# A change to a kernel

A Trainium2 kernel in raw Bass. Each change is traced through the code before it is run; then its result is given, and at the end why.

## The inputs

From the reference program:

~~~python
kernel_name = 'mk_adaln_d2_jaxref_r8_d8c63c'
~~~

The reference program's inputs, by name, type and shape:

~~~text
L0_attn_x: float32 [16, 256, 128]
L0_attn_Wattn: float32 [128, 384]
L0_attn_battn: float32 [384]
L0_attn_Wproj: float32 [128, 128]
L0_attn_bproj: float32 [128]
L0_attn_embk: float32 [128, 8]
L0_attn_embv: float32 [128, 8]
L0_ffn_gate_w: float32 [128, 8]
L0_ffn_c_fc: float32 [8, 128, 512]
L0_ffn_fc_bias: float32 [8, 1, 512]
L0_ffn_c_proj: float32 [8, 512, 128]
L0_ffn_proj_bias: float32 [8, 1, 128]
L0_c: float32 [16, 128]
L0_wmod: float32 [128, 768]
L1_attn_wq: float32 [128, 128]
L1_attn_bq: float32 [128]
L1_attn_wk: float32 [128, 128]
L1_attn_bk: float32 [128]
L1_attn_wv: float32 [128, 128]
L1_attn_bv: float32 [128]
L1_attn_wo: float32 [128, 128]
L1_attn_bo: float32 [128]
L1_attn_wi1: float32 [64, 128]
L1_attn_bi1: float32 [64]
L1_attn_wi2: float32 [1, 64]
L1_attn_bi2: float32 [1]
L1_ffn_Wr: float32 [128, 8]
L1_ffn_br: float32 [8]
L1_ffn_Wi: float32 [8, 128, 512]
L1_ffn_bi: float32 [8, 512]
L1_ffn_Wg: float32 [8, 128, 512]
L1_ffn_bg: float32 [8, 512]
L1_ffn_Wo: float32 [8, 512, 128]
L1_ffn_bo: float32 [8, 128]
L1_ffn_gamma: float32 [8, 128]
L1_ffn_beta: float32 [8, 128]
L1_c: float32 [16, 128]
L1_wmod: float32 [128, 768]
~~~

## The kernel

This version passes the check below. Parts that the changes do not touch are left out, as marked.

~~~python
from contextlib import ExitStack
import concourse.bass as bass
from concourse import mybir
ALU = mybir.AluOpType
ACT = mybir.ActivationFunctionType
AX = mybir.AxisListType
F32 = mybir.dt.float32
I32 = mybir.dt.int32
U32 = mybir.dt.uint32
BF16 = mybir.dt.bfloat16
P = 128
B, T, C, H = 16, 256, 128, 16
HD = C // H
NTOK = B * T
NT = NTOK // P
CH = 512
NCH = NTOK // CH
# ... lines 18 to 22 left out
TB = 8
TILES = T // TB
HALVES = 2 * B
E = 8
def view(ap, offset, dims):
    return bass.AP(ap.tensor, ap.offset + offset, [list(ap.ap[0])] + dims)
def wait(eng, sem, value):
    if isinstance(value, int) and value <= 0:
        return
    eng.wait_ge(sem, value)
def phase_semaphore(nc, k, name):
    sem = nc.alloc_semaphore(name)
    k.semaphores.append(sem)
    return sem
# ... lines 37 to 41 left out
class Chain:
    def __init__(self, eng, sem):
        self.eng, self.sem, self.n = eng, sem, 0
    def __call__(self, ins):
        self.n += 1
        ins.then_inc(self.sem, 1)
        self.eng.wait_ge(self.sem, self.n)
def norm_phase(nc, k, name, layer, beside, r):
    with ExitStack() as ctx:
        def sb(n, s, dt=F32):
            return ctx.enter_context(nc.sbuf_tensor(n + name, s, dt))
        def sem(n):
            return phase_semaphore(nc, k, n + name)
# ... lines 55 to 61 left out
        back, h_ready, rows_turned, ident_copied = sem("back"), sem("h_ready"), sem("rows_turned"), sem("ident_copied")
        block = ctx.enter_context(nc.Block())
        beside(block)
        def chunk(c):
            return 0 <= c < NCH
# ... lines 67 to 142 left out
def spread(sp, a, b, paced=None):
# ... lines 144 to 160 left out
def open_phase(nc, d, k, a):
    with ExitStack() as ctx:
        def sb(n, s, dt=F32):
            return ctx.enter_context(nc.sbuf_tensor(n, s, dt))
        def sem(n):
            return phase_semaphore(nc, k, n)
# ... lines 167 to 188 left out
        x_in = [sem(f"x_in{i}") for i in range(NCH)]
# ... lines 190 to 192 left out
        pool_step, dve_step = sem("pool_step0"), sem("dve_step0")
# ... lines 194 to 197 left out
        rstd_ready, shift_ready, norm_done, back, h_ready = (sem(n) for n in ("rstd_ready0", "shift_ready0", "norm_done0", "back0", "h_ready0"))
# ... lines 199 to 203 left out
        block = ctx.enter_context(nc.Block())
# ... lines 205 to 255 left out
        def _(pool):
# ... lines 257 to 308 left out
            for r in range(P // HD):
                step(pool.affine_select(out=m, in_=m, compare_op=ALU.not_equal, fill=1.0, base=-HD * r,
                                        pattern=[[0, 4], [-1, HD]], channel_multiplier=1))
# ... lines 312 to 504 left out
def rel_attention_phase(nc, k, a):
    with ExitStack() as ctx:
        def sb(n, s, dt=F32):
            return ctx.enter_context(nc.sbuf_tensor(n, s, dt))
        def sem(n):
            return phase_semaphore(nc, k, n)
# ... lines 511 to 519 left out
        gates, wproj = sb("gates0", [P, 2, 2, C]), sb("wproj_b0", [P, 2, C])
# ... lines 521 to 529 left out
        inv_copied, y_ready, projd, added = (sem(n) for n in ("inv_copied", "y_ready", "projd", "added"))
        wproj_ready, x_biased, stats_ready = (sem(n) for n in ("wproj_ready", "x_biased", "stats_ready_x"))
        gates_in = [sem(f"gates_in0{i}") for i in range(2)]
        summed, inv_ready, inv_spread, inv_turned = (sem(n) for n in ("summed", "inv_ready", "inv_spread", "inv_turned"))
        folded = sem("folded")
        block = ctx.enter_context(nc.Block())
        PAIRS = NP * B
        STEPS = PAIRS + NP + 1
        def exists(m):
            return 0 <= m < PAIRS
# ... lines 540 to 567 left out
        def _(sp):
            def gate_rows(b):
                wait(sp, wproj_ready, b - 1)
                wait(sp, x_biased, b - 1)
                sp.dma_start(gates[:, b % 2, :, :], bass.AP(k.gate_dram.tensor, 6 * C * b, [[0, P], [1, 2 * C]])).then_inc(gates_in[b % 2], 16)
            spread(sp, a, 1)
            sp.wait_ge(a.gates_out, 32)
            for b in range(2, B):
                if b % 2 == 0:
                    sp.wait_ge(a.q_out[b // 2], 16)
                sp.wait_ge(a.rel_ready, b - 1)
                gate_rows(b - 2)
                spread(sp, a, b, score)
            gate_rows(B - 2)
            gate_rows(B - 1)
        @block.gpsimd
        def _(pool):
# ... lines 585 to 597 left out
            def gate_weights(b):
# ... lines 599 to 601 left out
                xs = k.x[:, 2 * b:2 * b + 2, :]
# ... lines 603 to 630 left out
        def _(pe):
            def scores(m):
# ... lines 633 to 646 left out
                for s in range(2):
                    for hp in range(2):
                        for i in range(4):
                            for z in range(2):
                                tile = 4 * (2 * j + s) + i
                                near = slice(max(0, TB * tile - NREL), TB * (tile + 1))
                                at = T + TB * z - TB * tile
# ... lines 654 to 758 left out
        def _(dve):
# ... lines 760 to 780 left out
            def add(b):
                dve.wait_ge(projd, b + 1)
                dve.wait_ge(x_biased, b + 1)
                xs = k.x[:, 2 * b:2 * b + 2, :]
# ... lines 785 to 843 left out
KEPT = max(1, int(T * 0.3))
HALF, QUARTER = KEPT // 2, KEPT // 4
assert KEPT == 4 * QUARTER
def sparse_loads(sp, d, a):
# ... lines 848 to 855 left out
    sp.dma_start(a.bi2[:, :], bass.AP(d["L1_attn_bi2"].tensor, 0, [[0, P], [1, 1]]),
                 allow_slow_non_contiguous=True).then_inc(a.w_in, 16)
    for i, name in enumerate(("bk", "bv")):
        sp.dma_start(a.bkv[:, i * C:(i + 1) * C],
# ... lines 860 to 865 stand in the diff
            return ctx.enter_context(nc.sbuf_tensor(n, s, dt))
        def sem(n):
            return phase_semaphore(nc, k, n)
# ... lines 869 to 875 stand in the diff
        moments = k.moments
        std, rstd, shift = sb("std1", [P, NT]), sb("rstd1", [P, NT]), sb("shift1", [P, NT])
# ... lines 878 to 889 left out
        part = ctx.enter_context(nc.psum_tensor("ps_part1", [P, 2, 4, C], F32))
        part_ready, both_ready, gated, added = sem("part_ready"), sem("both_ready"), sem("gated_m"), sem("added0")
# ... lines 892 to 899 stand in the diff
        block = ctx.enter_context(nc.Block())
# ... lines 901 to 934 stand in the diff
                pe.wait_ge(norm_done, n + 1)
                wait(pe, h_ready, n)
                for j in range(4):
                    m = pe.transpose(ps_out[:, j * P:(j + 1) * P], normed[:, n % 2, j * P:(j + 1) * P], k.ident[:, :])
                m.then_inc(back, 1)
            def hidden(n):
                pe.wait_ge(h_ready, n + 1)
# ... lines 942 to 964 left out
            pe.transpose(ps_kv[:, 0, 0:C // 2], a.wi1_rows[:, :], k.ident[0:C // 2, 0:C // 2]).then_inc(w_turned, 1)
            for i in range(STEPS):
                if i == 2:
                    pe.wait_ge(w_copied, 3)
                    pe.wait_ge(wi2_ready, 1)
# ... lines 970 to 975 left out
                if chunk(i - 1):
                    to_columns(i - 1)
                if chunk(i - 2):
                    columns(i - 2)
# ... lines 980 to 986 stand in the diff
                    act.activation(part[:, n % 2, j, :], got[:, 0, t, :], ACT.Copy, scale=r.weight[:, t:t + 1]).then_inc(part_ready, 1)
            def deviation(n):
# ... lines 989 to 991 left out
            def normalize(n):
                act.wait_ge(shift_ready, n + 1)
                wait(act, back, n - 1)
# ... lines 995 to 999 left out
            def modulate(n):
                act.wait_ge(back, n + 1)
# ... lines 1002 to 1006 left out
                m.then_inc(h_ready, 1)
# ... lines 1008 to 1019 left out
            act.wait_ge(w_turned, 1)
            act.activation(w_T[:, :], ps_q[:, 0:3 * C], ACT.Copy).then_inc(w_copied, 1)
            act.activation(a.wo_T[:, :], ps_q[:, 3 * C:4 * C], ACT.Copy).then_inc(w_copied, 1)
            act.activation(wi1_T[:, :], ps_kv[:, 0, 0:C // 2], ACT.Copy).then_inc(w_copied, 1)
            weigh(0)
            act.wait_ge(bq_ready, 1)
            for i in range(STEPS):
# ... lines 1027 to 1036 left out
                if chunk(i - 2):
                    importance(i - 2)
                if chunk(i - 1):
                    modulate(i - 1)
# ... lines 1041 to 1048 stand in the diff
                dve.nop(nofuse=True)
                for j in range(4):
                    m = dve.bn_stats(stats[:, j, :], k.x[:, 4 * n + j, :])
# ... lines 1052 to 1057 left out
            def weigh(n):
                wait(dve, added, n - 1)
                dve.wait_ge(part_ready, 4 * (n + 1))
                for j in range(4):
# ... lines 1062 to 1067 stand in the diff
                dve.reciprocal(rstd[:, c], std[:, c]).then_inc(rstd_ready, 1)
                dve.wait_ge(rstd_ready, n + 1)
                dve.scalar_tensor_tensor(out=shift[:, c], in0=moments[:, c, 0], scalar=-1.0, in1=rstd[:, c],
                                         op0=ALU.mult, op1=ALU.mult).then_inc(shift_ready, 1)
            def keys_values(n, g):
                u = 2 * n + g
                dve.wait_ge(kv_ready, u + 1)
                dve.tensor_tensor(a.kv[:, 2 * u:2 * u + 2, :], ps_kv[:, g, :].rearrange("p (j c) -> p j c", j=2),
# ... lines 1076 to 1083 stand in the diff
                dve.nop(nofuse=True)
                for j in range(4):
                    t = 4 * n + j
                    m = dve.scalar_tensor_tensor(out=compared[:, j, :], in0=imp_row[:, t // 2 * T:(t // 2 + 1) * T],
                                                 scalar=imp_col[:, t:t + 1], in1=before[:, t % 2, :],
                                                 op0=ALU.subtract, op1=ALU.is_gt, accum_out=a.rank[:, t:t + 1])
                m.then_inc(ranked, 1)
            dve.tensor_scalar(wi2_rep[:, :], k.ones[0:C // 2, :], a.wi2[:, 0:1], None, ALU.mult).then_inc(wi2_ready, 1)
            dve.tensor_scalar(a.bq[:, :], a.bq[:, :], QK_SCALE, None, ALU.mult).then_inc(bq_ready, 1)
            for i in range(STEPS):
                if chunk(i - 1):
                    statistics(i - 1)
                if chunk(i):
# ... lines 1097 to 1102 stand in the diff
                    keys_values(i - 2, 0)
                    keys_values(i - 2, 1)
FLAT = 4 * KEPT
# ... lines 1106 to 1108 left out
def flat_pieces():
    pieces = []
    for h in range(4):
        r = 0
        while r < KEPT:
            c, at = divmod(KEPT * h + r, P)
# ... lines 1115 to 1118 left out
def sparse_attention_phase(nc, k, a):
    with ExitStack() as ctx:
        def sb(n, s, dt=F32):
            return ctx.enter_context(nc.sbuf_tensor(n, s, dt))
        def sem(n):
            return phase_semaphore(nc, k, n)
# ... lines 1125 to 1130 left out
        halved, quartered = sb("halved1", [P, 2, H, HALF]), sb("quartered1", [P, 2, H, QUARTER])
# ... lines 1132 to 1137 left out
        gates, wo = sb("gates1", [P, B, 2, C]), sb("wo_b1", [P, 2, C])
# ... lines 1139 to 1145 left out
        y_done, inv_copied, y_ready, projd = (sem(n) for n in ("y_done1", "inv_copied1", "y_ready1", "projd1"))
        added, biased, stats_ready = sem("added1"), sem("biased1"), sem("stats_ready_x1")
        gates_in, wo_ready = sem("gates_in1"), sem("wo_ready1")
# ... lines 1149 to 1152 left out
        block = ctx.enter_context(nc.Block())
        k_at, v_at, out_at = 0, P, 2 * P
        ROUNDS = 2 * B
        def exists(m):
            return 0 <= m < ROUNDS
# ... lines 1158 to 1160 left out
        def _(sp):
            sp.dma_start(gates[:, :, :, :].rearrange("p b i c -> p b (i c)"),
                         bass.AP(k.gate_dram.tensor, 3 * C, [[0, P], [6 * C, B], [1, 2 * C]])).then_inc(gates_in, 16)
            sp.wait_ge(values_clear, 1)
            for b in range(B):
                sp.wait_ge(v_ready, b + 1)
                wait(sp, y_ready, b - 2)
                for h, r, n, c, at in pieces:
                    sp.dma_start(view(v_flat[at:at + n, b % 3, c, :, :], HD * h, [[4 * HD, 4], [1, HD]]),
                                 view(v_rows[r:r + n, b % 2, :], HD * h, [[4 * HD, 4], [1, HD]])).then_inc(v_in[b % 2], 16)
# ... lines 1171 to 1242 left out
        def _(dve):
# ... lines 1244 to 1261 left out
            def add(b):
                dve.wait_ge(projd, b + 1)
                dve.wait_ge(biased, b + 1)
                xs = k.x[:, 2 * b:2 * b + 2, :]
# ... lines 1266 to 1330 left out
        def _(pool):
# ... lines 1332 to 1356 left out
            def gate_weights(b):
# ... lines 1358 to 1361 left out
                xs = k.x[:, 2 * b:2 * b + 2, :]
# ... lines 1363 to 1381 left out
TOPK = 2
FF = 4 * C
FK = FF // P
CAPACITY = int(1.25 * NTOK * TOPK / E)
XS = 2 * P
MAXH = NTOK // P
SC = NTOK * TOPK // P + E - 1
PAIR_TILES = (SC - E) // 2
XTILES = PAIR_TILES + SC - 2 * PAIR_TILES
def halves(j):
    return 2 if j < PAIR_TILES else 1
def first_half(j):
    return 2 * min(j, PAIR_TILES) + max(j - PAIR_TILES, 0)
KT = TOPK * NT
def route_tables(nc, k, r, name, gate_w, gate_b, weights):
    r.w_in, r.const_ready, pool_step = (phase_semaphore(nc, k, n + name) for n in ("w_in", "const_ready", "pool_step"))
    r.rows_act, r.rows_dve, r.h_stored = (phase_semaphore(nc, k, n + name) for n in ("rows_act", "rows_dve", "h_stored"))
    r.tables_in, r.weights_in = phase_semaphore(nc, k, "tables_in" + name), phase_semaphore(nc, k, "weights_in" + name)
    r.loads = 16 if gate_b is None else 32
    def beside(block):
        @block.sync
        def _(sp):
            sp.dma_start(r.w[:, :], gate_w).then_inc(r.w_in, 16)
            if gate_b is not None:
                sp.dma_start(r.bias[:, :], bass.AP(gate_b.tensor, 0, [[0, P], [1, E]])).then_inc(r.w_in, 16)
            for f, (_, b) in enumerate(weights.fc):
                for g in range(FK):
                    sp.dma_start(r.fc_biases[:, :, f, g], b[:, g * P:(g + 1) * P].rearrange("e p -> p e"),
                                 allow_slow_non_contiguous=True).then_inc(r.tables_in, 16)
            for i, t in enumerate(weights.rows):
                sp.dma_start(r.out_rows[:, i, :, :], bass.AP(t.tensor, 0, [[0, P], [1, E * C]])).then_inc(r.tables_in, 16)
            for n in range(NCH):
                sp.wait_ge(r.rows_act, n + 1)
                sp.wait_ge(r.rows_dve, n + 1)
                sp.dma_start(k.h_dram.rearrange("(n p) c -> p n c", p=P)[:, 4 * n:4 * n + 4, :],
                             r.rows[:, 4 * n:4 * n + 4, 0:C]).then_inc(r.h_stored, 16)
        @block.gpsimd
        def _(pool):
            step = Chain(pool, pool_step)
            def count(out, pattern, base=0, channel_multiplier=0):
                step(pool.iota(out, pattern, base=base, channel_multiplier=channel_multiplier,
                               allow_small_or_imprecise_dtypes=True))
            step(pool.memset(r.later[:, :], 0.0))
            step(pool.affine_select(out=r.later[:, :], in_=r.later[:, :], compare_op=ALU.is_gt, fill=-1.0, base=0,
                                    pattern=[[1, P]], channel_multiplier=-1))
# ... lines 1427 to 1434 left out
            pool.sem_inc(r.const_ready, 1)
    return beside
GROUP = 8
def route_phase(nc, k, r, name, biased, capacity, weights):
    with ExitStack() as ctx:
        def sb(n, s, dt=F32):
            return ctx.enter_context(nc.sbuf_tensor(n + name, s, dt))
        def sem(n):
            return phase_semaphore(nc, k, n + name)
# ... lines 1444 to 1459 left out
        late = sb("late", [P, KT, E])
        past_all = sb("past_all", [P, XTILES])
# ... lines 1462 to 1468 stand in the diff
        column_hit = sb("column_hit", [P, 2 * GROUP, SC])
        owner_T = sb("owner_T", [SC, P])
        owner = sb("owner", [P, SC])
        token_f, second, free = sb("token_f", [P, SC]), sb("second", [P, SC]), sb("free", [P, SC])
# ... lines 1473 to 1480 left out
        block = ctx.enter_context(nc.Block())
        @block.sync
        def _(sp):
            if r.resident:
                for e in range(E):
                    for f, (w, _) in enumerate(weights.fc):
                        sp.dma_start(r.fc[:, e, f, :], w[e, :, :]).then_inc(r.weights_in, 16)
                    sp.dma_start(r.proj[:, e, :, :], weights.proj[e, :, :].rearrange("(f p) c -> p f c", p=P)).then_inc(r.weights_in, 16)
            sp.wait_ge(r.h_stored, 16 * NCH)
        @block.tensor
        def _(pe):
            pe.wait_ge(r.const_ready, 1)
            pe.wait_ge(hit_ready, 1)
            h = hit[:, :, :, :].rearrange("p c t e -> p (c t e)")
            pe.matmul(ps[:, 0, :], later[:, :], h, start=True, stop=False)
            pe.wait_ge(upto_ready, 1)
            pe.matmul(ps[:, 1, 0:E], k.ones[:, :], upto[:, KT - 1, :], start=True, stop=True).then_inc(total_ready, 1)
            pe.matmul(ps[:, 0, :], k.ones[:, :], upto[:, :, :].rearrange("p n e -> p (n e)"), start=False, stop=True).then_inc(rank_ready, 1)
            for n in range(KT):
                if n % GROUP == 0:
                    pe.wait_ge(lane_ready, n // GROUP + 1)
                pe.wait_ge(column_ready, n + 1)
                pe.matmul(ps[0:SC, 2, 0:P], column_hit[:, n % (2 * GROUP), :], lane_hit[:, n // GROUP % 2, n % GROUP, :],
                          start=n == 0, stop=n == KT - 1).then_inc(placed, 1)
            pe.wait_ge(owner_copied, 1)
            pe.transpose(ps[:, 0, 0:SC], owner_T[:, :], k.ident[0:SC, 0:SC]).then_inc(owner_turned, 1)
        @block.scalar
        def _(act):
            act.wait_ge(gap_ready, 1)
            act.activation(gap[:, :], gap[:, :], ACT.Exp).then_inc(exp_ready, 1)
            for n in range(KT):
                if n % GROUP == 0:
                    act.wait_ge(eq_ready, n // GROUP + 1)
                wait(act, placed, n - 2 * GROUP + 1)
                act.activation(column_hit[:, n % (2 * GROUP), :], column_eq[:, n // GROUP % 2, n % GROUP, :], ACT.Copy,
                               scale=choice_id[:, n:n + 1]).then_inc(column_ready, 1)
            act.wait_ge(placed, KT)
            act.activation(owner_T[:, :], ps[0:SC, 2, 0:P], ACT.Copy).then_inc(owner_copied, 1)
        @block.vector
        def _(dve):
# ... lines 1521 to 1582 left out
            for g in range(KT // GROUP):
                wait(dve, column_ready, GROUP * (g - 1))
                dve.tensor_tensor(column_eq[:, g % 2, :, :], view(column[:, :], 0, [[0, GROUP], [1, SC]]),
                                  view(part_f[:, 0, :], GROUP * g, [[1, GROUP], [0, SC]]), ALU.is_equal).then_inc(eq_ready, 1)
# ... lines 1587 to 1589 left out
            at = tile_no[:, :, :]
# ... lines 1591 to 1601 left out
            dve.wait_ge(owner_turned, 1)
            step(dve.tensor_copy(owner[:, :], ps[:, 0, 0:SC]))
            step(dve.tensor_scalar(second[:, :], owner[:, :], float(NTOK), float(-NTOK), ALU.is_gt, ALU.mult))
# ... lines 1605 to 1610 stand in the diff
                                          op0=ALU.add, op1=ALU.add))
# ... lines 1612 to 1623 stand in the diff
    resident = r.resident
    with ExitStack() as ctx:
        def sb(n, s, dt=F32):
            return ctx.enter_context(nc.sbuf_tensor(n + name, s, dt))
        def sem(n):
            return phase_semaphore(nc, k, n + name)
        fc = sb("fc", [P, UNROLL, nf, FF])
        proj = sb("proj", [P, UNROLL, FK, C])
        fc_bias = sb("fc_bias", [P, UNROLL, nf * FK])
        fc_biases, out_rows, tables_in = r.fc_biases, r.out_rows, r.tables_in
# ... lines 1634 to 1650 left out
        halved, w_copied = sem("halved"), sem("w_copied")
        w_in = [sem(f"w_in{i}_") for i in range(UNROLL)]
        x_in = [sem(f"x_in{i}_") for i in range(ROWS)]
        x_turned, x_copied, fc_ready, act_ready = sem("x_turned"), sem("x_copied"), sem("fc_ready"), sem("act_ready")
        g_ready, out_ready, out_read, y_ready = sem("g_ready"), sem("out_ready"), sem("out_read"), sem("y_ready")
        stored = [sem(f"stored{i}_") for i in range(UNROLL)]
        block = ctx.enter_context(nc.Block())
        def exists(j):
# ... lines 1659 to 1664 stand in the diff
        def _(sp):
            if gated:
                sp.wait_ge(halved, 1)
            else:
                sp.wait_ge(tables_in, 16 * (nf * FK + nr))
            for j in range(0 if resident else XTILES):
                s = j % UNROLL
                wait(sp, out_ready, j - UNROLL + 1)
                e = sp.value_load(r.expert[0:1, j:j + 1], min_val=0, max_val=E - 1)
                for f, (w, _) in enumerate(weights.fc):
                    sp.dma_start(fc[:, s, f, :], w[bass.ds(e, 1), :, :].rearrange("o p f -> (o p) f")).then_inc(w_in[s], 16)
                sp.dma_start(proj[:, s, :, :], weights.proj[bass.ds(e, 1), :, :].rearrange("o (f p) c -> p (o f) c", p=P)).then_inc(w_in[s], 16)
# ... lines 1677 to 1686 stand in the diff
            def first_layer(n):
                slot, w = n % UNROLL, P * halves(n)
                if resident:
                    pe.wait_ge(w_copied, n + 1)
                else:
                    pe.wait_ge(w_in[slot], 16 * nw * count(n))
                pe.wait_ge(x_copied, n + 1)
                for g in range(2):
                    for l in range(nf):
                        wait(pe, act_ready, 2 * nf * (n - 1) + g * nf + l + 1)
# ... lines 1697 to 1700 left out
            def turn(n):
                slot = n % ROWS
                pe.wait_ge(x_in[slot], 16 * moved(n, ROWS))
# ... lines 1704 to 1707 left out
            def second_layer(j):
                s = j % UNROLL
                pe.wait_ge(g_ready if gated else act_ready, 2 * j + 2)
                wait(pe, out_read if gated else y_ready, j - 1)
# ... lines 1712 to 1724 left out
        def _(act):
            def copy_weights(n):
                s = n % UNROLL
                wait(act, out_ready, n - UNROLL + 1)
                wait(act, act_ready, 2 * nf * (n - UNROLL + 1))
                e = act.value_load(r.expert[0:1, n:n + 1], min_val=0, max_val=E - 1)
                act.activation(fc[:, s, :, :].rearrange("p l f -> p (l f)"), r.fc[:, bass.ds(e, 1), :, :].rearrange("p o l f -> p (o l f)"), ACT.Copy)
# ... lines 1732 to 1742 stand in the diff
                if exists(n):
                    if resident:
                        act.wait_ge(w_copied, n + 1)
                    slot, w = n % UNROLL, P * halves(n)
                    for g in range(2):
                        for l in range(nf):
                            act.wait_ge(fc_ready, 2 * nf * n + g * nf + l + 1)
                            wait(act, out_ready, n - 1)
                            out = (act1, act2)[l]
                            for f in (2 * g, 2 * g + 1):
                                m = act.activation(out[:, slot % 2, f, 0:w], ps_h[:, l, g, f % 2, 0:w],
                                                   ACT.Tanh if l else ACT.Gelu, scale=0.5 if l else 1.0,
                                                   bias=fc_bias[:, slot, l * FK + f:l * FK + f + 1])
                            m.then_inc(act_ready, 1)
                n = n + 1
                if exists(n):
# ... lines 1759 to 1765 stand in the diff
            dve.wait_ge(tables_in, 16 * (nf * FK + nr))
            if gated:
                dve.tensor_scalar(fc_biases[:, :, 1, :], fc_biases[:, :, 1, :], 0.5, None, ALU.mult).then_inc(halved, 1)
            def gate(n, g):
                slot, w = n % 2, P * halves(n)
                dve.wait_ge(act_ready, 4 * n + 2 * g + 2)
                a1 = act1[:, slot, 2 * g:2 * g + 2, 0:w]
                dve.scalar_tensor_tensor(out=a1, in0=act2[:, slot, 2 * g:2 * g + 2, 0:w], scalar=1.0, in1=a1,
                                         op0=ALU.add, op1=ALU.mult).then_inc(g_ready, 1)
            def rows(j):
                e = dve.value_load(r.expert[0:1, bass.ds(j, 1)], min_val=0, max_val=E - 1)
                return [view(out_rows[:, i, bass.ds(e, 1), :], 0, [[1, C]]) for i in range(nr)]
# ... lines 1778 to 1784 stand in the diff
                out_b, = rows(j)
                dve.wait_ge(out_ready, j + 1)
# ... lines 1787 to 1792 stand in the diff
                c = cen[:, s % 2, 0:n, :]
                dve.wait_ge(out_ready, j + 1)
                dve.scalar_tensor_tensor(out=c, in0=ps_o[:, s % 2, 0:P * n].rearrange("p (h c) -> p h c", c=C), scalar=0.5,
                                         in1=x_rows[:, j % ROWS, 0:n, :], op0=ALU.mult, op1=ALU.add).then_inc(out_read, 1)
# ... lines 1797 to 1808 left out
            def normalize(j, gamma, beta):
# ... lines 1810 to 1816 left out
                dve.wait_ge(scaled, j + 1)
                for h in range(halves(j)):
                    m = dve.scalar_tensor_tensor(out=y[:, s, h, :], in0=y[:, s, h, :], scalar=inv_std[:, s % 2, h:h + 1],
# ... lines 1820 to 1825 stand in the diff
                        held[j] = rows(j)
                    if exists(j + 1):
                        gate(j + 1, 0)
                    if exists(j):
                        residual(j, held[j][0])
                    if exists(j + 1):
                        gate(j + 1, 1)
                    if exists(j - 1):
# ... lines 1834 to 1839 stand in the diff
                pool.memset(exponent[:, :], -0.5).then_inc(exponent_ready, 1)
                pool.wait_ge(exponent_ready, 1)
            def gather(j):
                slot = j % ROWS
                for h in range(halves(j)):
                    c = first_half(j) + h
                    pool.indirect_dma_start(out=x_rows[:, slot, h, :], out_offset=None, in_=k.h_dram,
                                            in_offset=bass.IndirectOffsetOnAxis(ap=r.token[:, c:c + 1], axis=0)).then_inc(x_in[slot], 16)
            def scatter(j):
                slot = j % UNROLL
                pool.wait_ge(y_ready, j + 1)
                pool.nop(nofuse=True)
                for h in range(halves(j)):
                    c = first_half(j) + h
                    pool.indirect_dma_start(out=k.y_dram, out_offset=bass.IndirectOffsetOnAxis(ap=r.dest[:, c:c + 1], axis=0),
                                            in_=y[:, slot, h, :], in_offset=None).then_inc(stored[slot], 16)
# ... lines 1856 to 1863 stand in the diff
                if exists(j + ROWS):
# ... lines 1865 to 1876 stand in the diff
            return ctx.enter_context(nc.sbuf_tensor(n, s, dt))
        def sem(n):
            return phase_semaphore(nc, k, n)
        got, rows_in = r.got, r.rows_in
        part = ctx.enter_context(nc.psum_tensor("ps_part_f", [P, 3, 4, C], F32))
        both = sb("both_f", [P, 3, 4, C])
        part_ready, both_ready, gated, added = sem("part_ready_f"), sem("both_ready_f"), sem("gated_f"), sem("added_f")
        gates, gates_in, stored = r.gates, r.gates_in, sem("stored_f")
        block = ctx.enter_context(nc.Block())
        def chunk(n):
            return 0 <= n < NCH
        @block.scalar
        def _(act):
            for n in range(NCH):
                act.wait_ge(rows_in[n], 16 * TOPK)
                wait(act, both_ready, 4 * (n - 2))
                for j in range(4):
                    t = 4 * n + j
                    act.activation(part[:, n % 3, j, :], got[:, 0, t, :], ACT.Copy, scale=r.weight[:, t:t + 1]).then_inc(part_ready, 1)
        @block.vector
        def _(dve):
            def weigh(n):
                wait(dve, added, n - 2)
                dve.wait_ge(part_ready, 4 * (n + 1))
                for j in range(4):
                    t = 4 * n + j
                    dve.scalar_tensor_tensor(out=both[:, n % 3, j, :], in0=got[:, 1, t, :], scalar=r.weight[:, NT + t:NT + t + 1],
                                             in1=part[:, n % 3, j, :], op0=ALU.mult, op1=ALU.add).then_inc(both_ready, 1)
            def add(n):
                dve.wait_ge(gated, n + 1)
                xs = k.x[:, 4 * n:4 * n + 4, :]
                dve.tensor_tensor(xs, xs, both[:, n % 3, :, :], ALU.add).then_inc(added, 1)
# ... lines 1909 to 1914 left out
        def _(pool):
            pool.wait_ge(gates_in, 16)
            for n in range(NCH):
                pool.wait_ge(both_ready, 4 * (n + 1))
                y = view(both[:, n % 3, 0, :], 0, [[2 * C, 2], [C, 2], [1, C]])
                pool.tensor_tensor(y, y, view(gates[:, 2 * n, :], 0, [[C, 2], [0, 2], [1, C]]), ALU.mult).then_inc(gated, 1)
        @block.sync
        def _(sp):
            for n in range(LEAD, NCH):
                choice_rows(sp, k, r, n)
            out = d["out"].rearrange("(n p) c -> p n c", p=P)
            for n in range(NCH):
# ... lines 1927 to 1939 stand in the diff
        r.fc_biases, r.out_rows = sb("fc_biases", [P, E, len(weights.fc), FK]), sb("out_rows", [P, len(weights.rows), E, C])
        with ExitStack() as early:
            def tb(n, s):
                return early.enter_context(nc.sbuf_tensor(n + name, s, F32))
# ... lines 1944 to 1948 left out
            r.slot_id = tb("slot_id", [P, SC])
            r.rows = tb("h_rows", [P, NT, C + E])
            norm_phase(nc, k, "_n" + name, layer, route_tables(nc, k, r, name, gate_w, gate_b, weights), r)
            route_phase(nc, k, r, name, gate_b is not None, capacity, weights)
# ... lines 1953 to 1966 stand in the diff
            return ctx.enter_context(nc.sbuf_tensor(n, s, dt))
        a = Place()
        a.qT, a.kv = sb("qT1", [P, NTOK]), sb("kv1", [P, NT, 2 * C])
        a.wo_T = sb("wo_T", [P, C])
        a.rank, a.places = sb("rank", [P, NT]), sb("places", [P, KEPT])
        a.head_mask = sb("head_mask1", [P, 4])
        with ExitStack() as early:
            def tb(n, s):
                return early.enter_context(nc.sbuf_tensor(n, s, F32))
            a.w_rows = tb("w_rows1", [P, 4, C])
            a.wi1_rows, a.wi2, a.bi2 = tb("wi1_rows", [C // 2, C]), tb("wi2", [C // 2, 1]), tb("bi2", [P, 1])
            a.bq, a.bi1, a.bkv = tb("bq1", [P, 1]), tb("bi1", [C // 2, 1]), tb("bkv1", [P, 2 * C])
            clear_semaphores(nc, k)
# ... lines 1980 to 1988 stand in the diff
    w = Place()
    w.fc = [(d["L1_ffn_Wi"], d["L1_ffn_bi"]), (d["L1_ffn_Wg"], d["L1_ffn_bg"])]
    w.proj = d["L1_ffn_Wo"]
# ... lines 1992 to 1998 stand in the diff
    with ExitStack() as ctx:
        def sb(n, s, dt=F32):
            return ctx.enter_context(nc.sbuf_tensor(n, s, dt))
# ... lines 2002 to 2004 left out
        k.mod = sb("mod", [P, 2, 4, B])
        k.x = sb("x", [P, NT, C])
        k.moments = sb("moments_x", [P, NT, 2])
        k.gate_dram = nc.dram_tensor("gate_dram", (B, 2, 3, C), F32, kind="Internal").ap()
        k.h_dram = nc.dram_tensor("h_dram", (NTOK, C), F32, kind="Internal").ap()
        k.y_dram = nc.dram_tensor("y_dram", (TOPK * NTOK + SC * P, C), F32, kind="Internal").ap()
        layer0_attention(nc, d, k)
        layers_between(nc, d, k)
        layer1_experts(nc, d, k)
def layer0_attention(nc, d, k):
    with ExitStack() as ctx:
        def sb(n, s, dt=F32):
            return ctx.enter_context(nc.sbuf_tensor(n, s, dt))
# ... lines 2018 to 2023 left out
        a.head_mask, a.t_mask = sb("head_mask", [P, 4]), sb("t_mask", [P, TB])
# ... lines 2025 to 2032 left out
        a.spread_in = [phase_semaphore(nc, k, f"spread_in{i}") for i in range(2)]
        a.gate_rows = sb("gate_rows", [B, 2, 3, C])
        a.gates_out = phase_semaphore(nc, k, "gates_out")
        a.diag_ready, a.rel_ready = phase_semaphore(nc, k, "diag_ready"), phase_semaphore(nc, k, "rel_ready")
        with ExitStack() as early:
            def tb(n, s):
                return early.enter_context(nc.sbuf_tensor(n, s, F32))
# ... lines 2040 to 2065 left out
~~~

## The check

Each version is built for the chip and then run in the instruction-level simulator with its race detector on. The run must end, and the outputs must be finite and agree with the reference within bounds. A version can fail by a data race, a semaphore race, a deadlock, NaN or inf, wrong values, a read of memory that it has not written, or a refusal by the build. The simulator fills memory that was never written with NaN and refuses most reads of bytes that still belong to an earlier tile.

## Change 1, to the kernel above

~~~diff
--- before.py
+++ after.py
@@ -860,6 +860,20 @@
                      bass.AP(d["L1_attn_" + name].tensor, 0, [[0, P], [1, C]])).then_inc(a.w_in, 16)
     sp.wait_ge(a.w_in, 16 * 11)
 TINY = 2.0 ** -126
+def place_tables(pool, a, done):
+    step = Chain(pool, done)
+    before = a.before
+    step(pool.memset(before[:, :, :], -TINY))
+    step(pool.affine_select(out=before[:, :, :], in_=before[:, :, :], compare_op=ALU.is_gt, fill=0.0, base=0,
+                            pattern=[[P, 2], [-1, T]], channel_multiplier=1))
+    step(pool.memset(a.head_mask[:, :], 1.0))
+    for p in range(4):
+        m = a.head_mask[4 * HD * p:4 * HD * (p + 1), :]
+        step(pool.affine_select(out=m, in_=m, compare_op=ALU.is_ge, fill=0.0, base=0,
+                                pattern=[[-HD, 4]], channel_multiplier=1))
+        step(pool.affine_select(out=m, in_=m, compare_op=ALU.is_ge, fill=0.0, base=HD - 1,
+                                pattern=[[HD, 4]], channel_multiplier=-1))
+    step(pool.iota(a.places[:, :], [[1, KEPT]], base=0, channel_multiplier=0, allow_small_or_imprecise_dtypes=True))
 def middle_phase(nc, k, r, a):
     with ExitStack() as ctx:
         def sb(n, s, dt=F32):
@@ -869,7 +883,7 @@
         w_T = sb("w_T1", [P, 3 * C])
         wi1_T = sb("wi1_T", [P, C // 2])
         wi2_rep = sb("wi2_rep", [C // 2, P])
-        before = sb("before", [P, 2, T])
+        before = a.before
         got, rows_in = r.got, r.rows_in
         both = sb("both", [P, 2, 4, C])
         stats = sb("stats1", [P, 4, 6])
@@ -892,8 +906,8 @@
         gates, gates_in = r.gates, r.gates_in
         stats_ready, var_ready, std_ready = sem("stats_ready_m"), sem("var_ready_m"), sem("std_ready_m")
         rstd_ready, shift_ready, norm_done = sem("rstd_ready_m"), sem("shift_ready_m"), sem("norm_done_m")
-        back, h_ready, const_ready = sem("back_m"), sem("h_ready_m"), sem("const_ready_m")
-        w_turned, w_copied, wi2_ready, pool_step = sem("w_turned1"), sem("w_copied1"), sem("wi2_ready"), sem("pool_step_m")
+        back, h_ready = sem("back_m"), sem("h_ready_m")
+        w_turned, w_copied, wi2_ready = sem("w_turned1"), sem("w_copied1"), sem("wi2_ready")
         q_ready, kv_ready, hid_ready, imp_ready = sem("q_ready1"), sem("kv_ready1"), sem("hid_ready1"), sem("imp_ready1")
         q_copied, kv_copied, hid_copied, imp_copied = sem("q_copied1"), sem("kv_copied1"), sem("hid_copied1"), sem("imp_copied1")
         col_turned, col_ready, ranked, bq_ready = sem("col_turned"), sem("col_ready"), sem("ranked"), sem("bq_ready")
@@ -901,34 +915,10 @@
         STEPS = NCH + 3
         def chunk(n):
             return 0 <= n < NCH
-        @block.sync
-        def _(sp):
-            for n in range(LEAD, NCH):
-                choice_rows(sp, k, r, n)
         @block.gpsimd
         def _(pool):
-            step = Chain(pool, pool_step)
-            def gate(n):
-                pool.wait_ge(both_ready, 4 * (n + 1))
-                if n == 0:
-                    pool.wait_ge(gates_in, 16)
-                y = view(both[:, n % 2, 0, :], 0, [[2 * C, 2], [C, 2], [1, C]])
-                pool.tensor_tensor(y, y, view(gates[:, 2 * n, :], 0, [[C, 2], [0, 2], [1, C]]), ALU.mult).then_inc(gated, 1)
-            gate(0)
-            step(pool.memset(before[:, :, :], -TINY))
-            step(pool.affine_select(out=before[:, :, :], in_=before[:, :, :], compare_op=ALU.is_gt, fill=0.0, base=0,
-                                    pattern=[[P, 2], [-1, T]], channel_multiplier=1))
-            step(pool.memset(a.head_mask[:, :], 1.0))
-            for p in range(4):
-                m = a.head_mask[4 * HD * p:4 * HD * (p + 1), :]
-                step(pool.affine_select(out=m, in_=m, compare_op=ALU.is_ge, fill=0.0, base=0,
-                                        pattern=[[-HD, 4]], channel_multiplier=1))
-                step(pool.affine_select(out=m, in_=m, compare_op=ALU.is_ge, fill=0.0, base=HD - 1,
-                                        pattern=[[HD, 4]], channel_multiplier=-1))
-            pool.iota(a.places[:, :], [[1, KEPT]], base=0, channel_multiplier=0,
-                      allow_small_or_imprecise_dtypes=True).then_inc(const_ready, 1)
-            for n in range(1, NCH):
-                gate(n)
+            for n in range(LEAD, NCH):
+                slot_rows(pool, k, r, n)
         @block.tensor
         def _(pe):
             def to_columns(n):
@@ -980,7 +970,7 @@
         @block.scalar
         def _(act):
             def weigh(n):
-                act.wait_ge(rows_in[n], 16 * TOPK)
+                act.wait_ge(rows_in[n], 16 * 4 * TOPK)
                 wait(act, both_ready, 4 * (n - 1))
                 for j in range(4):
                     t = 4 * n + j
@@ -1041,8 +1031,8 @@
         @block.vector
         def _(dve):
             def statistics(n):
+                xs = k.x[:, 4 * n:4 * n + 4, :]
                 dve.wait_ge(gated, n + 1)
-                xs = k.x[:, 4 * n:4 * n + 4, :]
                 dve.tensor_tensor(xs, xs, both[:, n % 2, :, :], ALU.add).then_inc(added, 1)
                 dve.wait_ge(added, n + 1)
                 wait(dve, var_ready, n)
@@ -1062,6 +1052,12 @@
                     t = 4 * n + j
                     dve.scalar_tensor_tensor(out=both[:, n % 2, j, :], in0=got[:, 1, t, :], scalar=r.weight[:, NT + t:NT + t + 1],
                                              in1=part[:, n % 2, j, :], op0=ALU.mult, op1=ALU.add).then_inc(both_ready, 1)
+            def gate(n):
+                dve.wait_ge(both_ready, 4 * (n + 1))
+                if n == 0:
+                    dve.wait_ge(gates_in, 16)
+                y = view(both[:, n % 2, 0, :], 0, [[2 * C, 2], [C, 2], [1, C]])
+                dve.tensor_tensor(y, y, view(gates[:, 2 * n, :], 0, [[C, 2], [0, 2], [1, C]]), ALU.mult).then_inc(gated, 1)
             def invert(n):
                 c = slice(4 * n, 4 * n + 4)
                 dve.wait_ge(std_ready, n + 1)
@@ -1076,8 +1072,6 @@
                                   view(a.bkv[:, :], 0, [[0, 2], [1, 2 * C]]), ALU.add).then_inc(kv_copied, 1)
             def rank(n):
                 dve.wait_ge(col_turned, n + 1)
-                if n == 0:
-                    dve.wait_ge(const_ready, 1)
                 dve.tensor_copy(imp_col[:, 4 * n:4 * n + 4], ps_col[:, 0:4]).then_inc(col_ready, 1)
                 dve.wait_ge(col_ready, n + 1)
                 wait(dve, ranked, n)
@@ -1097,6 +1091,8 @@
                     weigh(i)
                 if chunk(i - 1):
                     invert(i - 1)
+                if chunk(i):
+                    gate(i)
                 if chunk(i - 3):
                     rank(i - 3)
                 if chunk(i - 2):
@@ -1462,7 +1458,8 @@
         more = sb("more", [P, E, MAXH])
         slot = sb("slot_f", [P, KT])
         tile_e = sb("tile_e", [P, XTILES])
-        slot_i, part_i = sb("slot_i", [P, KT], I32), sb("part_i", [P, 2, KT], I32)
+        slot_i = sb("slot_i", [P, KT], I32) if r.slot is None else r.slot
+        part_i = sb("part_i", [P, 2, KT], I32)
         part_f = sb("part_f", [P, 2, KT])
         lane_hit = sb("lane_hit", [P, 2, GROUP, P])
         column_eq = sb("column_eq", [P, 2, GROUP, SC])
@@ -1605,6 +1602,8 @@
             step(dve.scalar_tensor_tensor(out=token_f[:, :], in0=owner[:, :], scalar=-1.0, in1=second[:, :],
                                           op0=ALU.add, op1=ALU.add))
             step(dve.tensor_scalar(r.token[:, :], token_f[:, :], 0.0, None, ALU.max))
+            if r.slot is not None:
+                return
             step(dve.scalar_tensor_tensor(out=free[:, :], in0=owner[:, :], scalar=0.0, in1=slot_id[:, :],
                                           op0=ALU.is_equal, op1=ALU.mult))
             step(dve.scalar_tensor_tensor(out=r.dest[:, :], in0=owner[:, :], scalar=-1.0, in1=free[:, :],
@@ -1612,12 +1611,18 @@
 UNROLL = 4
 ROWS = 8
 LEAD = 2
+def slot_rows(pool, k, r, n):
+    for c in range(TOPK):
+        for t in range(4 * n, 4 * n + 4):
+            pool.indirect_dma_start(out=r.got[:, c, t, :], out_offset=None, in_=k.y_dram,
+                                    in_offset=bass.IndirectOffsetOnAxis(ap=r.slot[:, c * NT + t:c * NT + t + 1], axis=0)
+                                    ).then_inc(r.rows_in[n], 16)
 def choice_rows(sp, k, r, n):
     for c in range(TOPK):
         first = c * NT + 4 * n
         sp.dma_start(r.got[:, c, 4 * n:4 * n + 4, :],
                      k.y_dram.rearrange("(n p) c -> p n c", p=P)[:, first:first + 4, :]).then_inc(r.rows_in[n], 16)
-def expert_phase(nc, k, r, name, weights, gated, ahead):
+def expert_phase(nc, k, r, name, weights, gated, ahead, aside):
     nf = len(weights.fc)
     nr = len(weights.rows)
     nw = nf + 2
@@ -1659,6 +1664,8 @@
             return 0 <= j < XTILES
         def count(j):
             return j // UNROLL + 1
+        def written(j):
+            return moved(j) if gated else len(range(j, -1, -UNROLL))
         def moved(j, ring=UNROLL):
             return sum(halves(i) for i in range(j % ring, j + 1, ring)) if j >= 0 else 0
         @block.sync
@@ -1677,10 +1684,15 @@
                 sp.dma_start(fc_bias[:, s, :], fc_biases[:, bass.ds(e, 1), :, :]).then_inc(w_in[s], 16)
             if ahead:
                 ahead(sp)
+            for j in range(0 if gated else XTILES):
+                at, n = P * first_half(j), halves(j)
+                sp.wait_ge(y_ready, j + 1)
+                sp.dma_start(k.y_dram[at:at + P * n, :].rearrange("(h p) c -> p h c", p=P),
+                             y[:, j % UNROLL, 0:n, :]).then_inc(stored[j % UNROLL], 16)
             sp.dma_start(r.gates[:, :, :], bass.AP(k.gate_dram.tensor, r.gates_at, [[0, P], [6 * C, B], [1, C]])).then_inc(r.gates_in, 16)
             for i in range(UNROLL):
-                sp.wait_ge(stored[i], 16 * moved(XTILES - 1 - (XTILES - 1 - i) % UNROLL))
-            for n in range(LEAD):
+                sp.wait_ge(stored[i], 16 * written(XTILES - 1 - (XTILES - 1 - i) % UNROLL))
+            for n in range(LEAD if gated else 0):
                 choice_rows(sp, k, r, n)
         @block.tensor
         def _(pe):
@@ -1732,11 +1744,10 @@
                 act.activation(fc_bias[:, s, :], fc_biases[:, bass.ds(e, 1), :, :].rearrange("p o l f -> p (o l f)"), ACT.Copy)
                 act.activation(proj[:, s, :, :].rearrange("p f c -> p (f c)"), r.proj[:, bass.ds(e, 1), :, :].rearrange("p o f c -> p (o f c)"),
                                ACT.Copy).then_inc(w_copied, 1)
-            if resident:
+            if gated:
                 act.wait_ge(r.weights_in, 16 * E * (nf + 1))
                 act.wait_ge(tables_in, 16 * (nf * FK + nr))
-                if gated:
-                    act.wait_ge(halved, 1)
+                act.wait_ge(halved, 1)
                 copy_weights(0)
                 copy_weights(1)
             for n in range(-1, XTILES + 1):
@@ -1759,7 +1770,7 @@
                     act.wait_ge(x_turned, n + 1)
                     wait(act, fc_ready, 2 * nf * (n - 1))
                     act.activation(x_T[:, n % 2, 0:P * halves(n)], ps_x[:, 0:P * halves(n)], ACT.Copy).then_inc(x_copied, 1)
-                    if resident and exists(n + 1) and n >= 1:
+                    if gated and exists(n + 1) and n >= 1:
                         copy_weights(n + 1)
         @block.vector
         def _(dve):
@@ -1778,7 +1789,7 @@
             def each(row, j):
                 return view(row, 0, [[0, halves(j)], [1, C]])
             def y_free(j):
-                wait(dve, stored[j % UNROLL], 16 * moved(j - UNROLL))
+                wait(dve, stored[j % UNROLL], 16 * written(j - UNROLL))
                 dve.nop(nofuse=True)
             def finish(j):
                 s = j % UNROLL
@@ -1787,6 +1798,14 @@
                 y_free(j)
                 dve.tensor_tensor(y[:, s, 0:halves(j), :], ps_o[:, s % 2, 0:P * halves(j)].rearrange("p (h c) -> p h c", c=C),
                                   each(out_b, j), ALU.add).then_inc(y_ready, 1)
+            def copy_weights(n):
+                s = n % UNROLL
+                wait(dve, act_ready, 2 * nf * (n - UNROLL + 1))
+                e = dve.value_load(r.expert[0:1, n:n + 1], min_val=0, max_val=E - 1)
+                dve.tensor_copy(fc[:, s, :, :].rearrange("p l f -> p (l f)"), r.fc[:, bass.ds(e, 1), :, :].rearrange("p o l f -> p (o l f)"))
+                dve.tensor_copy(fc_bias[:, s, :], fc_biases[:, bass.ds(e, 1), :, :].rearrange("p o l f -> p (o l f)"))
+                dve.tensor_copy(proj[:, s, :, :].rearrange("p f c -> p (f c)"),
+                                r.proj[:, bass.ds(e, 1), :, :].rearrange("p o f c -> p (o f c)")).then_inc(w_copied, 1)
             def residual(j, out_b):
                 s = j % UNROLL
                 n = halves(j)
@@ -1820,6 +1839,10 @@
                                                  in1=beta, op0=ALU.mult, op1=ALU.add)
                 m.then_inc(y_ready, 1)
             held = {}
+            if not gated:
+                dve.wait_ge(r.weights_in, 16 * E * (nf + 1))
+                for j in range(3):
+                    copy_weights(j)
             for j in range(-1, XTILES + 1):
                 if gated:
                     if exists(j):
@@ -1834,6 +1857,8 @@
                         normalize(j - 1, held[j - 1][1], held[j - 1][2])
                 elif exists(j):
                     finish(j)
+                    if exists(j + 3):
+                        copy_weights(j + 3)
         @block.gpsimd
         def _(pool):
             if gated:
@@ -1856,8 +1881,6 @@
             for j in range(ROWS):
                 gather(j)
             for j in range(XTILES + 1):
-                if not gated and exists(j - 1):
-                    scatter(j - 1)
                 if gated and exists(j):
                     pool.wait_ge(var_ready, j + 1)
                     pool.tensor_tensor(inv_std[:, j % 2, 0:halves(j)], moments[:, j % 2, 0:halves(j), 1], exponent[:, 0:halves(j)], ALU.pow).then_inc(inv_ready, 1)
@@ -1865,12 +1888,19 @@
                     if gated:
                         pool.wait_ge(out_read, j + 1)
                         pool.nop(nofuse=True)
-                    elif j == 0:
+                    else:
                         pool.wait_ge(x_turned, j + 1)
                         pool.nop(nofuse=True)
                     gather(j + ROWS)
                 if gated and exists(j - 1):
                     scatter(j - 1)
+            if not gated:
+                aside(pool)
+                for i in range(UNROLL):
+                    pool.wait_ge(stored[i], 16 * written(XTILES - 1 - (XTILES - 1 - i) % UNROLL))
+                pool.nop(nofuse=True)
+                for n in range(LEAD):
+                    slot_rows(pool, k, r, n)
 def final_phase(nc, d, k, r):
     with ExitStack() as ctx:
         def sb(n, s, dt=F32):
@@ -1927,13 +1957,14 @@
                 sp.wait_ge(added, n + 1)
                 sp.dma_start(out[:, 4 * n:4 * n + 4, :], k.x[:, 4 * n:4 * n + 4, :]).then_inc(stored, 16)
             sp.wait_ge(stored, 16 * NCH)
-def experts(nc, d, k, name, layer, gate_w, gate_b, capacity, weights, gated, ahead, then):
+def experts(nc, d, k, name, layer, gate_w, gate_b, capacity, weights, gated, ahead, aside, then):
     with ExitStack() as ctx:
         def sb(n, s, dt=F32):
             return ctx.enter_context(nc.sbuf_tensor(n + name, s, dt))
         r = Place()
         r.weight, r.expert = sb("weight", [P, KT]), sb("expert", [P, XTILES], I32)
-        r.token, r.dest = sb("token", [P, SC], I32), sb("dest", [P, SC], I32)
+        r.token, r.dest = sb("token", [P, SC], I32), sb("dest", [P, SC], I32) if gated else None
+        r.slot = None if gated else sb("slot", [P, KT], I32)
         r.resident = True
         if r.resident:
             r.fc, r.proj = sb("fc_all", [P, E, len(weights.fc), FF]), sb("proj_all", [P, E, FK, C])
@@ -1953,14 +1984,14 @@
         r.got = sb("got", [P, TOPK, NT, C])
         r.gates, r.gates_in, r.gates_at = sb("gates", [P, B, C]), phase_semaphore(nc, k, "gates_in_" + name), (3 * layer + 2) * C
         r.rows_in = [phase_semaphore(nc, k, f"rows_in{n}_" + name) for n in range(NCH)]
-        expert_phase(nc, k, r, "_x" + name, weights, gated, ahead)
+        expert_phase(nc, k, r, "_x" + name, weights, gated, ahead, aside)
         then(r)
-def layer0_experts(nc, d, k, ahead, then):
+def layer0_experts(nc, d, k, ahead, aside, then):
     w = Place()
     w.fc = [(d["L0_ffn_c_fc"], d["L0_ffn_fc_bias"].rearrange("e o f -> (e o) f"))]
     w.proj = d["L0_ffn_c_proj"]
     w.rows = [d["L0_ffn_proj_bias"]]
-    experts(nc, d, k, "_m0", 0, d["L0_ffn_gate_w"], None, CAPACITY, w, False, ahead, then)
+    experts(nc, d, k, "_m0", 0, d["L0_ffn_gate_w"], None, CAPACITY, w, False, ahead, aside, then)
 def layers_between(nc, d, k):
     with ExitStack() as ctx:
         def sb(n, s, dt=F32):
@@ -1980,9 +2011,13 @@
             a.w_in = phase_semaphore(nc, k, "w_in1")
             def ahead(sp):
                 sparse_loads(sp, d, a)
+            a.before = tb("before", [P, 2, T])
+            pool_step = phase_semaphore(nc, k, "pool_step_m")
+            def aside(pool):
+                place_tables(pool, a, pool_step)
             def then(r):
                 middle_phase(nc, k, r, a)
-            layer0_experts(nc, d, k, ahead, then)
+            layer0_experts(nc, d, k, ahead, aside, then)
             clear_semaphores(nc, k)
         sparse_attention_phase(nc, k, a)
 def layer1_experts(nc, d, k):
@@ -1992,7 +2027,7 @@
     w.rows = [d["L1_ffn_bo"], d["L1_ffn_gamma"], d["L1_ffn_beta"]]
     def then(r):
         final_phase(nc, d, k, r)
-    experts(nc, d, k, "_m1", 1, d["L1_ffn_Wr"], d["L1_ffn_br"], None, w, True, None, then)
+    experts(nc, d, k, "_m1", 1, d["L1_ffn_Wr"], d["L1_ffn_br"], None, w, True, None, None, then)
 class Place:
     pass
 def build(nc, d):
~~~

### Trace

1. The hunks, in order.
 - `place_tables`: pool writes `a.before`, `a.head_mask`, `a.places` through a `Chain`.
 - Middle phase: `before` aliases `a.before`; `const_ready` and `pool_step` go; the sync block goes; pool now issues `slot_rows` for n in 2..7; act waits `16 * 4 * TOPK`; `gate` moves to dve; the `const_ready` wait goes.
 - Route: `slot_i` aliases `r.slot`; an early `return` skips `free` and `r.dest`.
 - `slot_rows` added; `written` counts stores.
 - Expert sp: linear stores of `y`, new `stored` counts, `choice_rows` only when gated.
 - Expert act/dve: ungated `copy_weights` moves to dve.
 - Expert pool: scatter gone when ungated, `x_turned` wait for every j, then `aside`, `stored` waits, `slot_rows`.
 - `experts` and `layers_between`: plumbing, `a.before`, semaphore `pool_step_m`.

2. Constants: NTOK 4096, NT 32, NCH 8, KT 64, SC = 64+7 = 71, PAIR_TILES 31, XTILES = 31+9 = 40. Ungated nf = 1, nr = 1.

3. Does `before` hold data when dve's `rank` reads it? `aside(pool)` runs in the expert phase's block, and each `step` waits for its own increment. The middle block comes after. `a.before` comes from `tb` of the enclosing stack, alive through `then(r)`. `head_mask` and `places` sit in the outer stack and are written under the same names. The slices start at partitions 0, 32, 64, 96. `pool_step_m` differs from the route's `pool_step_m0`. That closes.

4. Stores: tile j waits `y_ready` j+1 and writes rows `P * first_half(j)`. Tile 0 gives rows 0–255, tile 30 gives 7680–7935, tile 31 (first half 62) 7936–8063, tile 39 (first half 70) 8960–9087. All 9088 rows are covered without overlap, inside 8192+9088.
 `written(j)`: `range(j,-1,-4)` has j//4+1 items, and is empty for j = -4..-1. `y_free(4)` waits `stored[0]` 16, `y_free(39)` waits 16*9. The end waits ask for tiles 36..39, 16*10 each. Ten stores per slot give 160. Tile j+4's store cannot be issued before `stored` for j is complete, so no two share a count in flight.

5. Could sp block dve? sp passes `tables_in`, then `ahead`, which waits only for its own loads at 16*11, then the stores. dve's `y_free` waits on stores that need only earlier `y_ready`. No cycle.

6. Weight copies on dve. Tile n uses slot n%4. Copies 0, 1, 2 precede the loop, after `weights_in` 16*8*2 = 256, matching two loads per expert, and after `tables_in`. After `finish(0)`, `copy_weights(3)` writes unused slot 3.
 The act version waited `out_ready`; dve's does not. Can `proj` be overwritten while PE reads it? After `finish(j)`, which waits `out_ready` j+1, copy j+3 overwrites tile j-1's slot. For j = 1: slot 0, previous tile 0, `out_ready` is already 2. `fc_bias` is read by act; the kept wait is 2*(n-3) = 2*j, all of tile j-1. `fc` is read before those activations. Closed by `finish`'s wait.
 Last: j = 36 copies 39; j+3 stops there.

7. Can PE or act starve on `w_copied`? Before `finish(j)` the count is j+3, so tiles through j+2 are ready, while `finish(j)` needs tile j and, since PE runs `first_layer(j+1)` before `second_layer(j)`, tile j+1. PE's loop lines are left out, but the old act code also copied only a tile or two ahead. Act's read of `fc_bias` waits `w_copied` n+1, raised by the last of three copies; VectorE is a strict FIFO per the Trainium skill's TensorE page. The operands are flat SBUF rows, legal for dve.

8. Pool gathers: `gather(j+8)` refills the slot of tile j. Formerly `scatter(j-1)` gave part of the ordering; now `x_turned` j+1 does it directly. The ungated `finish` does not read `x_rows`, so the PE turn is its last reader. For j = 31, `gather(39)` is the last. PE's wait stays `16 * moved(n, ROWS)` with unchanged increments.

9. Do the gathers of results name the right row? Tile half c, lane p lands in row 128c+p. The placement matmul uses `part_f` column and lane for column n, n = c*NT+t from the `p (c t e)` flattening; `slot_rows` uses `c * NT + t`. Weight columns t and NT+t match. The lines making `slot_i` and `part_i` are left out; the shown names agree with column = slot/128. Late tokens: the old code read every row c*NTOK+t of `y_dram`, so every choice must already have had a place, or NaN would have come through. All rows of 0–9087 are written, so each such slot is finite.

10. Ordering of those gathers: pool waits all four `stored` at 160 before the first `slot_rows`. The DMA page of the Trainium skill says the full completion count means the data has landed, so a read after it is safe. The n ≥ 2 gathers run later on the same queue. Each n gives 2*4 DMAs of 16 = 128, equal to `16 * 4 * TOPK`. The gated side keeps 16*TOPK with two `choice_rows` DMAs. Layer 1 scatters into `y_dram` after act has waited on all eight `rows_in`.

11. `gate` on dve. Trip i = 0: `weigh(0)` raises `both_ready` to 4, `gate(0)` waits 4 and `gates_in` 16, and raises `gated` to 1. i = 1: `statistics(0)` waits `gated` 1, raises `added` to 1; `weigh(1)`, `gate(1)`. i = 2: `statistics(1)`, then `weigh(2)` needs `added` 1 before reusing slot 0. i = 7: `gate(7)`; i = 8: `statistics(7)` waits 8. `invert(i-1)` waits act's `std_ready`, which follows statistics already issued; nothing in act's printed lines waits on `gated`. The data hazards inside dve carry semaphores. The operands are three free dims in SBUF.

12. Route `return`: both remaining lines concern `free` and `r.dest`, unused ungated because `scatter` is never called. `r.slot` lives in `experts`' stack, so route's end does not free it.

13. Space: `before` adds 2048 bytes to layer 0's expert phase. A rough sum of the printed buffers there (`x` 16, `kv` 32, `qT1` 16, weights 32, `got` 32, gates 8, rings near 38, small ones) is about 190 KiB against about 208; hidden buffers remain, but old middle-phase space is unchanged.

14. The riskiest new access is dve's overwrite of `proj` without its `out_ready` wait, closed by `finish(j)`'s `dve.wait_ge(out_ready, j + 1)`; next is the gather through `r.slot`, whose layout lines are left out. More `value_load` registers on dve are the remaining unknown. The forecast is a pass.

Verdict before the run: it passes the check (chance of passing: 83 in 100).

### Result

The version failed with a data race.

~~~text
RaceCondition: Serialization hazard (Pool instruction with Q7 core 2 reading SBUF partitions 32-47 then Pool instruction with Q7 core 0 reading SBUF partitions 32-47): the earlier instruction completes at semaphore $145 >= 144 and engine Pool has only waited for $145 >= 128 when the current instruction issues; two Q7 cores both reading, or both writing, the same 16 SBUF partitions at the same time can corrupt data and hang the Pool engine (seen on trn2 hardware). Make the Pool engine wait for the earlier instruction's completion before it issues the current one.
Earlier instruction:
I-14352 :  PL DMACopy out=[dt.float32@x_rows_x_m0_set:[[2048, 128], [1, 128]]] in=[dt.float32@h_dram_set:[[128, 4096], [1, 128]], dt.int32@token_m0_set+63:[[71, 128], [1, 1]], R[Pool_last_index_14350]] queue=qPoolDynamic mode=Copy oob_is_err=True cce_op=AluOpType.bypass single_packet=False ant_dge_precooked=False  update:S[x_in0__x_m0]+=16
Current instruction:
I-14398 :  PL TensorScalarAffineSelect wait:S[pool_step_m]>=5 out=[dt.float32@head_mask1_set+128:[[4, 32], [1, 4]]] in=[R[Pool_zero], dt.float32@head_mask1_set+128:[[4, 32], [1, 4]]] base=0 pattern=[[-8, 4]] channel_multiplier=1 compare_op=AluOpType.is_ge fill_value=nan  update:S[pool_step_m]++1
~~~

## Trying a fix

The earlier instruction is `gather(32)`: `first_half(32)` is 63, hence `token_m0_set+63`, and its slot is 0. Tiles 0, 8, 16, 24 add 32 each to `x_in0`, giving 128; tile 32 has one half, giving 144. Pool's last `x_turned` wait is for j = 31, so it proves gathers only through tile 31. The added `aside(pool)` then runs `place_tables`, whose slice `head_mask[32:64]` puts core 0 on partitions 32-47, which core 2 reads for the gather's indices. `Chain` waits only for its own steps. One repair is to prove gathers 32 to 39 complete before the first partition-shifted operation. `x_turned` at `XTILES` does so, since `turn(n)` waits on its tile's `x_in`; placed before `aside(pool)`, one wait covers all eight slots and slices 32, 64, 96.

~~~diff
--- before.py
+++ after.py
@@ -1896,4 +1896,5 @@
                     scatter(j - 1)
             if not gated:
+                pool.wait_ge(x_turned, XTILES)
                 aside(pool)
                 for i in range(UNROLL):
~~~

Pool's wait for `x_turned` 40 follows PE's waits on all eight `x_in` semaphores, so no gather is in flight when `place_tables` starts. PE's last turn depends on gathers already issued and on act, dve and the sp stores, none of which waits for `aside`; no cycle appears. Later `slot_rows` follow a fully waited `Chain`. Space and counts are unchanged. The remaining risk is a second hidden fault in the weight copies or result gathers. Chance of passing: 85 in 100.

The patched version passed the check.

The pass confirms that `pool.wait_ge(x_turned, XTILES)` clears the hazard in the simulator; the patched version was not run on a chip. It is a cure: PE's `turn` follows each tile's gathers. That `x_turned` rises once per turn rests on a left-out line, though act's printed `x_turned, n + 1` agrees. It gives up overlap of the tables with the last eight tiles; waiting on each `x_in` would hold Pool for no PE turn.

## Why change 1 failed

The deciding rule, two Q7 cores on the same 16 partitions, comes from the message; the hazard is real on trn2. That Pool order is no barrier between cores comes from the GPSIMD page of the Trainium skill. In the earlier kernel `scatter(39)` made Pool wait for `y_ready` 40, which follows the PE turn of every gathered tile, and the tables came only after `gate(0)` in the following phase.

The trace in hindsight. Step 3 wrote "The slices start at partitions 0, 32, 64, 96" and closed on ownership of the bytes. It did not compare the Q7 cores of those slices with Pool work still in flight. Step 8 named `gather(39)` as the last gather but asked only who reads `x_rows`, not whether Pool had waited for its completion.

The move out of the next block, with `scatter` and its `y_ready` waits gone, removed the separation, which no step weighed. Step 8 took `x_turned` as the replacement for `scatter(j-1)`, but those waits stop at 32 while the `y_ready` waits ran to 40. Step 14 therefore ranked other accesses as the riskiest and forecast a pass.

To carry over. When a Pool instruction can be issued while an earlier one is in flight, map the Q7 cores of both to partitions; in a compute instruction, count the cores from the operand's start partition. Where two different cores would both read, or both write, the same 16 partitions, check that Pool has waited for the earlier instruction's full completion, by an explicit drain or a wait, for example directly or through a later consumer. With a ring of gathers, this includes the last ones, which no refill waits for.
